# A change to a kernel

A Trainium2 kernel in raw Bass. Each change is traced through the code before it is run; then its result is given, and at the end why.

## The inputs

From the reference program:

~~~python
kernel_name = 'mk_conv_attn_hybrid_d2_conv_nhwc256_r4_418cd7'
~~~

The reference program's inputs, by name, type and shape:

~~~text
x: float32 [32, 56, 56, 64]
L0_conv_kernel: float32 [3, 3, 64, 64]
L1_attn_Wk: float32 [64, 64]
L1_attn_bk: float32 [64]
L1_attn_Wq: float32 [64, 64]
L1_attn_bq: float32 [64]
L1_attn_Wv: float32 [64, 64]
L1_attn_bv: float32 [64]
L1_attn_Wr: float32 [64, 64]
L1_attn_br: float32 [64]
L1_ffn_Wg: float32 [64, 8]
L1_ffn_bg: float32 [8]
L1_ffn_W1: float32 [8, 64, 256]
L1_ffn_b1: float32 [8, 256]
L1_ffn_W2: float32 [8, 256, 64]
L1_ffn_b2: float32 [8, 64]
~~~

## The kernel

This version passes the check below. Parts that the changes do not touch are left out, as marked.

~~~python
from contextlib import ExitStack
import concourse.bass as bass
from concourse import mybir
F32 = mybir.dt.float32
F32R = mybir.dt.float32r
ALU = mybir.AluOpType
ACT = mybir.ActivationFunctionType
AX = mybir.AxisListType
IMAGES, HW, C = 32, 56, 64
PAIRS = IMAGES // 2
TOKENS = HW * HW
J = TOKENS // 64
NB = 7
JB = J // NB
BL = JB * 64
ROWS = HW // NB
TQ, TR = 112, 28
LC = 112
CH = BL // LC
NCH = NB * CH
PADW, PADH = HW + 2, HW + 1
E, HID = 8, 256
NQ = E * HID // 128
HB = 4
EPS = 1e-5
CONV_EPS = 0.001
GROUPS = 64 // 8
NEG = -3.0e38
JG = ((0, 4), (4, 7))
def plan():
    steps = []
    def at(slot, name, *args, behind=0):
        steps.append((round(slot, 3), len(steps), name, args, behind))
    for s in range(NB * NQ):
        b, q = divmod(s, NQ)
        at(s, "ffn", b, q, behind=1)
        if q % 2 == 1:
            at(s, "y", b, q // 2, behind=1)
        if q == 0 and b >= 1:
            at(s + 4.4, "fin", b - 1, behind=1)
    last = NB * NQ
    at(last, "start")
    at(last + .1, "start_wb")
    at(last + .3, "fin", NB - 1, behind=1)
    def second(b, s, behind=0):
        at(s, "ln_a", 1, b, behind=behind)
# ... lines 47 to 72 left out
    for b in range(NB):
# ... lines 74 to 79 left out
        at(s + 2.8, "ln_c", 0, b)
        k, qv0, qv1, qs = (4.1, 4.6, 5.2, 6.3) if b < NB - 1 else (4.1, 4.8, 4.85, 4.9)
        at(s + k, "k", b)
        at(s + qv0, "qv", b, 0)
# ... lines 84 to 96 left out
    for b, s in enumerate((75, 81, 87, 93, 19, 23, 27)):
        second(b, s, behind=int(b >= FIRST_BEHIND))
    for b, s in enumerate((91, 97, 97, 98, 98, 102, 113)):
        at(s, "res", b)
    steps.sort(key=lambda x: (x[0], x[1]))
    return [(name, args, behind) for _, _, name, args, behind in steps]
FIRST_BEHIND = 4
SCHEDULE = plan()
PRE_KINDS = ("tx", "gs", "cv", "yt", "k", "qv", "qb", "kt", "ctx", "m", "out", "xf", "lg", "wt", "fin")
FILLS = [(s[0],) + s[1] for s in SCHEDULE if s[0] in PRE_KINDS]
BEHIND = {(s[0],) + s[1]: s[2] for s in SCHEDULE if s[0] in PRE_KINDS}
FILLS_FIRST = [f for f in FILLS if not BEHIND[f]]
FILLS_LAST = [f for f in FILLS if BEHIND[f]]
assert len(FILLS) % 2 == 0 and len(FILLS_FIRST) % 2 == 0
def build_program(nc, x, conv, Wk, bk, Wq, bq, Wv, bv, Wr, br, Wg, bg, W1, b1, W2, b2, out):
    ctx = ExitStack()
    with ctx:
        def sb(name, shape, dt=F32):
            return ctx.enter_context(nc.sbuf_tensor(name, shape, dt))
        def sem(name):
            return ctx.enter_context(nc.semaphore(name))
# ... lines 118 to 121 left out
        QT = pad_qv[:, 0:NCH * 128].rearrange("p (h k) -> p h k", k=128)
        VT = pad_qv[:, NCH * 128:].rearrange("p (h k) -> p h k", k=128)
        conv_y = sb("conv_y", [128, TOKENS])
        keys = sb("keys", [128, TOKENS])
        ln_x = sb("ln_x", [128, 2, JB, C])
        ln_sq = sb("ln_sq", [128, JB, C])
        ln_s = sb("ln_s", [128, 2, 5, JB])
        Q = sb("Q", [128, 2, BL])
# ... lines 130 to 138 left out
        acc = sb("acc", [128, 2, JB, 64])
        out_sb = sb("out_sb", [128, 2, JB, C])
        W1hi = sb("W1hi", [128, E * HID], F32R)
        W1lo = sb("W1lo", [128, E * HID], F32R)
        W2s = sb("W2s", [128, NQ, C])
        Wg2 = sb("Wg2", [128, 2, E], F32R)
        conv_w = sb("conv_w", [128, 6, C])
        WT4 = sb("WT4", [128, 4, 128])
        sel = sb("sel", [128, E, 128], F32R)
        ident = sb("ident", [128, 128])
        head_mask = sb("head_mask", [128, 128])
        pair_mean = sb("pair_mean", [128, 128])
        pair_diff = sb("pair_diff", [128, 128])
        ctx_m = sb("ctx_m", [128, 128])
        mix = ctx_m
        bqv = sb("bqv", [LC, 256])
        bkr = sb("bkr", [128, 2])
        b1T = sb("b1T", [128, NQ])
        b2T = sb("b2T", [128, E])
        bg_sb = sb("bg_sb", [128, E])
        rev = sb("rev", [128, E])
        bns = sb("bns", [128, 2, NB, 6])
        gn = sb("gn", [128, 20])
        mhalf = sb("mhalf", [128, JB])
        euler = sb("euler", [128, JB])
        kst = sb("kst", [128, NB])
        kred = sb("kred", [128, 3])
        lg = sb("lg", [128, 5, JB, E])
        gs7 = sb("gs7", [128, 9, JB])
        w32 = sb("w32", [128, 2, JB, 32])
        w1_raw = keys[:, 0:E * HID]
        sel_raw = conv_y[:, 0:E * 128].rearrange("p (e m) -> p e m", e=E)
        w_raw = conv_y[:, E * 128:E * 128 + 512].rearrange("p (w m) -> p w m", w=4)
        conv_raw = conv_y[:, 1536:1536 + 384].rearrange("p (w m) -> p w m", w=6)
        conv_abs = conv_y[:, 1920:1920 + 384].rearrange("p (w m) -> p w m", w=6)
        wg_raw = conv_y[:, 2304:2304 + E]
        KT = raw_kt
        psum = ctx.enter_context(nc.psum_tensor("psum", [128, 8, 512], F32))
        PRE0, YBS, FB = 4, (3, 6), 7
        def sems(names):
            return {name: sem(name) for name in names.split()}
        S = sems("weights_loaded consts_pool consts_dve weights_t x_loaded0 x_loaded1 raw_loaded00 raw_loaded01 raw_loaded10 raw_loaded11 "
                 "pre_full0 pre_full1 pre_free0 pre_free1 wb_full wb_free "
                 "h_full h_ready h_used y_free acc_added out_stored0 out_stored1 res_copied "
                 "gn_dve gn_pool ln_dve ln_pool ln_act hi_dve hl_pool qs_dve kmax_dve exp_act qmul_pool "
                 "gate_dve lg_dve gate_pool")
        PER = dict(x_loaded0=16, x_loaded1=16, raw_loaded00=32, raw_loaded01=32, raw_loaded10=32, raw_loaded11=32,
                   wb_full=NB * E, wb_free=NB * E,
                   h_full=2 * NB * NQ, h_ready=2 * NB * NQ, h_used=NB * NQ, y_free=NB * E,
                   acc_added=NB * (E - 1), out_stored0=16 * 4, out_stored1=16 * 3, res_copied=NB,
                   gn_dve=12, gn_pool=1, ln_dve=2 * NB * 5, ln_pool=2 * NB, ln_act=2 * NB, hi_dve=NB, hl_pool=NB,
                   qs_dve=4 * NB, kmax_dve=2, exp_act=2, qmul_pool=NB,
                   gate_dve=20 * NB, lg_dve=NB, gate_pool=NB)
        def at(name, n, c):
            value = n * PER[name] + max(c, 0)
            return S[name], max(value, 0) if isinstance(value, int) else value
        def place(n, fill):
            turn = n + BEHIND[fill]
            before = len(FILLS_FIRST) // 2 + (turn - 1) * (len(FILLS) // 2)
            fills = FILLS
            if isinstance(turn, int) and turn <= 0:
                before, fills = 0, FILLS_FIRST
            elif isinstance(turn, int) and turn == PAIRS:
                fills = FILLS_LAST
            k = fills.index(fill)
            return k % 2, before + k // 2
        def bank_of(n, *fill):
            return psum[:, PRE0 + place(n, fill)[0], :]
        def filled(n, *fill):
            if isinstance(n, int) and n < 0:
                return S["pre_full0"], 0
            bank, before = place(n, fill)
            return S[f"pre_full{bank}"], before + 1
        def empty(n, *fill):
            bank, before = place(n, fill)
            return S[f"pre_free{bank}"], before
        def emptied(n, *fill):
            if isinstance(n, int) and n < 0:
                return S["pre_free0"], 0
            bank, before = place(n, fill)
            return S[f"pre_free{bank}"], before + 1
        def drained(n, *fills, by=None):
            last = {}
            for fill in sorted(fills, key=FILLS.index):
                bank, before = place(n, fill)
                last[bank] = before + 1
            return [(S[f"pre_free{bank}"], value) for bank, value in last.items()
                    if by is None or place(n, by)[0] != bank]
        def latest(kind, n, steps):
            last = {}
            for offset, fill in sorted(steps, key=lambda s: (s[0] + BEHIND[s[1]], FILLS.index(s[1]))):
                if not (isinstance(n, int) and n + offset < 0):
                    bank, before = place(n + offset, fill)
                    last[bank] = before + 1
            return [(S[f"{kind}{bank}"], value) for bank, value in last.items()]
        def all_filled(n, *steps):
            return latest("pre_full", n, steps)
        def all_drained(n, *steps):
            return latest("pre_free", n, steps)
        def pre_free(n, fill):
            return S[f"pre_free{place(n, fill)[0]}"]
        xp = x.rearrange("(n i) h w c -> n i (h w c)", i=2)
        op = out.rearrange("(n i) h w c -> n i (h w c)", i=2)
        def turns(eng, pre, ffn):
            def turn(n, front, back):
                for name, args, behind in SCHEDULE:
                    if (behind and back) or (not behind and front):
                        step = ffn if name in ("ffn", "y", "start", "start_wb") else pre
                        if step is not None:
                            step(n - behind, name, *args)
            turn(0, True, False)
            turn(1, True, True)
            with eng.Fori(2, PAIRS) as n:
                turn(n, True, True)
            turn(PAIRS, False, True)
        block = ctx.enter_context(nc.Block())
        @block.sync
        def _(sp):
            def row(n):
                return n if isinstance(n, int) else bass.ds(n, 1)
            def pre(n, name, *a):
                if name == "tx" and a == (0, 0):
                    if isinstance(n, int) and n == 0:
                        sp.wait_ge(S["consts_dve"], 1)
                    sp.wait_ge(*filled(n - 1, "ctx"))
                    load_raw_at(n, 0, 0)
                    load_raw_at(n, 0, 1)
                if name == "gs":
                    sp.wait_ge(*at("res_copied", n - 1, NB))
                    load_tok_at(n, 0, 0, JB * FIRST_BEHIND)
                if name == "cv" and a == (NB - 1,):
                    sp.wait_ge(*at("ln_dve", n, 0))
                    load_tok_at(n, 1, JB * FIRST_BEHIND, J)
                if name == "raw_free":
                    sp.wait_ge(*filled(n, "tx", 0, 3 if a[1] == 0 else 6))
                    load_raw_at(n, 1, a[1])
                if name == "fin":
                    b = a[0]
                    sp.wait_ge(*emptied(n, "fin", b))
                    dst = op[row(n)]
                    if not isinstance(n, int):
                        dst = dst.rearrange("o i m -> (o i) m")
                    dst = dst.rearrange("i (p j c) -> (i p) j c", p=64, c=C)
                    sp.dma_start(dst[:, JB * b:JB * b + JB, :], out_sb[:, b % 2, :, :]).then_inc(S[f"out_stored{b % 2}"], 16)
            def load_raw_at(n, i, part):
                src = xp[row(n), i]
                if not isinstance(n, int):
                    src = src.rearrange("o m -> (o m)")
                r = slice(16 * part, min(16 * part + 16, TR))
                body = src.rearrange("(q r c) -> q r c", q=TQ, r=TR)
                loaded = S[f"raw_loaded{i}{part}"]
                sp.dma_start(raw_kt[0:TQ, r, 64:128], body[:, r]).then_inc(loaded, 16)
                sp.dma_start(raw_kt[2:TQ, r, 0:64], body[0:TQ - 2, r]).then_inc(loaded, 16)
            def load_tok_at(n, part, j0, j1):
                src = xp[row(n)]
                if not isinstance(n, int):
                    src = src.rearrange("o i m -> (o i) m")
                src = src.rearrange("i (p j c) -> (i p) j c", p=64, c=C)
                sp.dma_start(x_tok[:, j0:j1, :], src[:, j0:j1, :]) \
                    .then_inc(S[f"x_loaded{part}"], 16)
            turns(sp, pre, None)
            sp.wait_ge(*at("out_stored0", PAIRS, 0))
            sp.wait_ge(*at("out_stored1", PAIRS, 0))
        @block.gpsimd
        def _(pool):
            count = 0
            def const(ins):
                nonlocal count
                count += 1
                ins.then_inc(S["consts_pool"], 1)
                pool.wait_ge(S["consts_pool"], count)
            const(pool.memset(ident[:, :], 0.0))
            const(pool.affine_select(out=ident[:, :], in_=ident[:, :], compare_op=ALU.not_equal, fill=1.0,
                                     base=0, pattern=[[-1, 128]], channel_multiplier=1))
            const(pool.memset(head_mask[:, :], 1.0))
            hm = head_mask[:, :].rearrange("p (g k) -> p g k", k=GROUPS)
            const(pool.affine_select(out=hm, in_=hm, compare_op=ALU.is_ge, fill=0.0, base=0,
                                     pattern=[[-GROUPS, 16], [0, GROUPS]], channel_multiplier=1))
            const(pool.affine_select(out=hm, in_=hm, compare_op=ALU.is_ge, fill=0.0, base=GROUPS - 1,
                                     pattern=[[GROUPS, 16], [0, GROUPS]], channel_multiplier=-1))
            const(pool.memset(pair_mean[:, :], 0.0))
            const(pool.memset(pair_diff[:, :], 0.0))
            for m, signs in ((pair_mean, (0.5, 0.5)), (pair_diff, (0.5, -0.5))):
                for half in range(2):
                    for u in range(2):
                        v = m[64:128, 64 * half:64 * half + 64].rearrange("p (g u) -> p g u", u=2)
                        const(pool.affine_select(out=v, in_=v, compare_op=ALU.not_equal, fill=signs[u], base=-u,
                                                 pattern=[[-2, 32], [0, 2]], channel_multiplier=1))
            pool.wait_ge(S["consts_dve"], 2)
            for i in range(2):
                for part in range(2):
                    v = sel_raw[64 * i:64 * i + 64, :, 64 * i:64 * i + 64]
                    const(pool.affine_select(out=v, in_=v, compare_op=ALU.not_equal, fill=1.0, base=-E * part,
                                             pattern=[[-1, E], [0, 64]], channel_multiplier=1))
            assert count == POOL_CONSTS
            def ln_at(layer, b):
                return layer * NB + b
            def pre(n, name, *a):
                if name == "gs_end":
                    pool.wait_ge(*at("gn_dve", n, 6))
                    pool.tensor_tensor(gn[:, 14:16], gn[:, 12:14], mhalf[:, 0:2], ALU.pow).then_inc(S["gn_pool"], 1)
                elif name == "ln_b":
                    k = ln_at(*a)
                    pool.wait_ge(*at("ln_dve", n, 5 * k + 4))
                    pool.tensor_tensor(ln_s[:, k % 2, 4, :], ln_s[:, k % 2, 3, :], mhalf[:, :], ALU.pow) \
                        .then_inc(S["ln_pool"], 1)
                elif name == "hl":
                    b = a[0]
                    k = ln_at(1, b)
                    pool.wait_ge(*at("hi_dve", n, b + 1))
                    pool.tensor_tensor(xhl[:, b % 2, :, 1, :].bitcast(F32R), ln_x[:, k % 2, :, :],
                                       xhl[:, b % 2, :, 0, :], ALU.subtract).then_inc(S["hl_pool"], 1)
                elif name == "qn":
                    b = a[0]
                    pool.wait_ge(*at("qs_dve", n, 2 * NB + 2 * b + 2))
                    q = QT[0:LC, CH * b:CH * b + CH, :].rearrange("p c (g k) -> p (c g) k", k=GROUPS)
                    pool.tensor_tensor(q, q, q_sum[:, b % 2, :].unsqueeze(2).to_broadcast(
                        [LC, CH * 16, GROUPS]), ALU.mult).then_inc(S["qmul_pool"], 1)
                elif name == "gate_b":
                    b = a[0]
                    pool.wait_ge(*at("gate_dve", n, 20 * b + 12))
                    pool.tensor_tensor(gs7[:, 5, :], euler[:, :], gs7[:, 4, :], ALU.pow).then_inc(S["gate_pool"], 1)
            def ffn(n, name, *a):
                if name == "y" and a[1] >= 1:
                    b, e = a
                    pool.wait_ge(*at("y_free", n, b * E + e + 1))
                    pool.wait_ge(*at("acc_added", n, b * (E - 1) + e - 1))
                    s = acc[:, b % 2, :, :].rearrange("p j c -> p (j c)")
                    pool.tensor_tensor(s, s, y_tmp[:, e % 2, :], ALU.add).then_inc(S["acc_added"], 1)
            turns(pool, pre, ffn)
        @block.scalar
        def _(act):
            loads = 0
            def load(dst, src):
                nonlocal loads
                act.dma_start(dst, src, allow_slow_non_contiguous=True).then_inc(S["weights_loaded"], 16)
                loads += 1
            act.wait_ge(S["consts_dve"], 2)
            for i in range(2):
                h = slice(64 * i, 64 * i + 64)
                for w, mat in enumerate((Wq, Wv, Wk, Wr)):
                    load(w_raw[h, w, h], mat)
                load(w1_raw[h, :].rearrange("d (e h) -> d e h", e=E), W1.rearrange("e d h -> d e h"))
                load(wg_raw[h, :], Wg)
                load(bkr[h, 0:1], bk.rearrange("(c o) -> c o", o=1))
                load(bkr[h, 1:2], br.rearrange("(c o) -> c o", o=1))
                load(b2T[h, :], b2.rearrange("e c -> c e"))
                load(bqv[:, h], bq.unsqueeze(0).to_broadcast([LC, 64]))
                load(bqv[:, 128 + 64 * i:192 + 64 * i], bv.unsqueeze(0).to_broadcast([LC, 64]))
                load(conv_raw[h, 0:3, :], conv[i].rearrange("x ci co -> ci x co"))
            load(conv_raw[64:128, 3:6, :], conv[2].rearrange("x ci co -> ci x co"))
            load(W2s[:, :, :], W2.rearrange("e (k p) c -> p (e k) c", p=128))
            load(b1T[:, :], b1.rearrange("e (k p) -> p (e k)", p=128))
            load(bg_sb[:, :], bg.unsqueeze(0).to_broadcast([128, E]))
            assert loads == WEIGHT_LOADS
            def pre(n, name, *a):
# ... lines 395 to 399 left out
                elif name == "tx":
                    i, g = a
                    src = bank_of(n, name, *a)
                    used = [(-1, ("qb", NB - 1)), (-1, ("ctx",))] if a == (0, 0) else []
                    for full in all_filled(n, (0, fill), *used):
                        act.wait_ge(*full)
                    dst = xpad[:, i, 0:HW, 1:1 + HW].rearrange("p r (h q) -> p r h q", h=2)[:, :, :, 4 * g:4 * g + 4]
                    act.copy(dst, src[:, 0:448].rearrange("p (k r h) -> p r h k", k=4, h=2)) \
                        .then_inc(pre_free(n, (name,) + a), 1)
                elif name == "cv":
                    b = a[0]
                    src = bank_of(n, name, b)
                    used = [(-1, ("yt", NB - 1, 1))] if b == 0 else []
                    for full in all_filled(n, (0, fill), *used):
                        act.wait_ge(*full)
                    act.activation(conv_y[:, BL * b:BL * b + BL], src[:, 0:BL], ACT.Relu) \
                        .then_inc(pre_free(n, (name,) + a), 1)
                elif name == "qb":
                    b = a[0]
                    for full in all_filled(n, (0, fill), *([(0, ("out", b - 2))] if b >= 2 else [])):
                        act.wait_ge(*full)
                    src = bank_of(n, name, b)
# ... lines 422 to 437 left out
            def wb(n, b, e):
                act.wait_ge(*at("wb_full", n, b * E + e + 1))
                act.wait_ge(*at("y_free", n, b * E + e - 1))
                act.copy(wb_sb[:, e % 2, :], psum[:, FB, 0:BL]).then_inc(S["wb_free"], 1)
            def gelu(n, s):
                if isinstance(n, int) and n == 0 and s == 0:
                    act.wait_ge(S["weights_loaded"], 16 * WEIGHT_LOADS)
                act.wait_ge(*at("h_used", n, s + 1 - HB))
                for i in range(2):
                    k = 2 * s + i
                    act.wait_ge(*at("h_full", n, k + 1))
                    act.activation(h_sb[:, s % HB, i, :], psum[:, k % 3, 0:BL], ACT.Gelu,
                                   bias=b1T[:, s % NQ:s % NQ + 1]).then_inc(S["h_ready"], 1)
            def ffn(n, name, *a):
# ... lines 452 to 455 left out
                if name == "ffn":
                    b, q = a
                    s = b * NQ + q
                    if s + 1 < NB * NQ:
                        gelu(n, s + 1)
                    if q % 2 == 0 and (b, q // 2) != (NB - 1, E - 1):
                        x = b * E + q // 2 + 1
                        wb(n, x // E, x % E)
            turns(act, pre, ffn)
        @block.tensor
        def _(pe):
            pe.wait_ge(S["consts_pool"], POOL_CONSTS)
            def prepare_weights():
                pe.wait_ge(S["weights_loaded"], 16 * WEIGHT_LOADS)
                for w in range(4):
                    ins = pe.transpose(psum[:, 0, 128 * w:128 * w + 128], w_raw[:, w, :], ident[:, :])
                ins.then_inc(S["weights_t"], 1)
                pe.wait_ge(S["consts_dve"], DVE_CONSTS)
            def pre(n, name, *a):
                if name not in PRE_KINDS:
                    return
                if name == "gs" and isinstance(n, int) and n == 0:
                    prepare_weights()
                dst, full = bank_of(n, name, *a), S[f"pre_full{place(n, (name,) + a)[0]}"]
                pe.wait_ge(*empty(n, name, *a))
                if name == "tx":
# ... lines 482 to 484 left out
                    for r in range(4):
                        ins = pe.transpose(dst[:, TQ * r:TQ * r + TQ], raw_kt[0:TQ, 4 * g + r, :],
                                           ident[0:TQ, 0:TQ])
                elif name == "gs":
                    pe.wait_ge(*at("gn_dve", n, 4))
                    pe.matmul(dst[:, 0:4], pair_mean[:, :], gn[:, 0:4], start=True, stop=True)
                    ins = pe.matmul(dst[:, 4:8], pair_diff[:, :], gn[:, 0:4], start=True, stop=True)
                elif name == "cv":
                    b = a[0]
                    last_row = min(ROWS * b + ROWS, HW - 1)
                    pe.wait_ge(*at("gn_dve", n, 9 + last_row // 14))
                    for t in range(6):
                        r0, dx = ROWS * b + t // 3, t % 3
                        for i in range(2):
                            ins = pe.matmul(dst[64 * i:64 * i + 64, 0:BL], conv_w[:, t, :],
                                            xpad[:, i, r0:r0 + ROWS, dx:dx + HW], start=(t == 0), stop=(t == 5))
                elif name == "yt":
# ... lines 502 to 505 left out
                    for j in range(*JG[g]):
                        o = 128 * (j - JG[g][0])
                        if o == 0:
                            ins = pe.matmul(dst[0:64, o:o + 128], cols[:, JB * b + j, :], ident[:, :],
                                            start=True, stop=True)
                        else:
                            ins = pe.transpose(dst[0:64, o:o + 128], cols[:, JB * b + j, :], ident[:, :])
                elif name == "k":
                    b = a[0]
                    pe.wait_ge(*at("ln_dve", n, 5 * b + 5))
                    ins = pe.matmul(dst[:, 0:BL], WT4[:, 2, :], ln_x[:, b % 2, :, :].rearrange("p j c -> p (j c)"),
                                    start=True, stop=True)
                elif name == "qv":
# ... lines 519 to 521 left out
                    for c in range(2):
                        o = LC * (2 * g + c)
                        ins = pe.matmul(dst[0:LC, 256 * c:256 * c + 256], t[:, o:o + LC],
                                        WT4[:, 0:2, :].rearrange("p w m -> p (w m)"), start=True, stop=True)
                elif name == "qb":
                    b = a[0]
                    pe.wait_ge(*at("qmul_pool", n, b + 1))
                    for c in range(CH):
                        ins = pe.transpose(dst[:, LC * c:LC * c + LC], QT[0:LC, CH * b + c, :],
                                           ident[0:LC, 0:LC])
                elif name == "kt":
                    b = a[0]
                    pe.wait_ge(*at("exp_act", n, 1))
                    for c in range(CH):
                        o = BL * b + LC * c
                        ins = pe.transpose(dst[0:LC, 128 * c:128 * c + 128], keys[:, o:o + LC], ident[:, :])
                elif name == "ctx":
                    for free in drained(n, ("kt", NB - 2), ("kt", NB - 1), by=(name,) + a):
                        pe.wait_ge(*free)
                    for c in range(NCH):
                        ins = pe.matmul(dst[:, 0:128], VT[0:LC, c, :], KT[0:LC, c, :],
                                        start=(c == 0), stop=(c == NCH - 1))
                elif name == "m":
                    for free in drained(n, ("ctx",), by=(name,) + a):
                        pe.wait_ge(*free)
                    ins = pe.matmul(dst[:, 0:128], ctx_m[:, :], WT4[:, 3, :], start=True, stop=True)
                elif name == "out":
                    b = a[0]
                    for free in drained(n, ("m",), ("qb", b), by=(name,) + a):
                        pe.wait_ge(*free)
                    ins = pe.matmul(dst[:, 0:BL], mix[:, :], Q[:, b % 2, :], start=True, stop=True)
                elif name == "xf":
                    b, g = a
                    pe.wait_ge(*at("hl_pool", n, b + 1))
                    for j in range(*JG[g]):
                        o = 128 * (j - JG[g][0])
                        ins = pe.transpose(dst[:, o:o + 128], xhl[:, b % 2, j, :, :].rearrange("p a c -> p (a c)"),
                                           ident[:, :])
                elif name == "lg":
# ... lines 561 to 566 left out
                elif name == "wt":
                    b, g = a
                    pe.wait_ge(*at("gate_dve", n, 20 * b + 20))
                    for j in range(*JG[g]):
                        o = 128 * (j - JG[g][0])
                        ins = pe.transpose(dst[0:32, o:o + 128], w32[:, b % 2, j, :], ident[:, :])
                elif name == "fin":
                    b = a[0]
                    pe.wait_ge(*at("acc_added", n, (E - 1) * (b + 1)))
                    sums = acc[:, b % 2, :, :].rearrange("p j t -> p (j t)")
                    for j in range(0, JB, 2):
# ... lines 578 to 594 left out
            def wb(n, b, e):
                pe.wait_ge(*at("wb_free", n, b * E + e))
                if e == 0:
                    for free in drained(n, ("wt", b, 0), ("wt", b, 1)):
                        pe.wait_ge(*free)
                pe.matmul(psum[:, FB, 0:BL], sel[:, e, :], wT[:, JB * b:JB * b + JB, :], start=True, stop=True) \
                    .then_inc(S["wb_full"], 1)
# ... lines 602 to 623 left out
        def _(dve):
            count = 0
            def const(ins, hold=True):
                nonlocal count
                count += 1
                ins.then_inc(S["consts_dve"], 1)
                if hold:
                    dve.wait_ge(S["consts_dve"], count)
# ... lines 632 to 638 left out
            const(dve.memset(wT[:, :, :].bitcast(F32), 0.0))
            dve.wait_ge(S["consts_pool"], POOL_CONSTS)
            const(dve.tensor_copy(sel[:, :, :], sel_raw))
            def prepare_weights():
# ... lines 643 to 661 left out
                def done(ins):
                    ins.then_inc(S["ln_dve"], 1)
# ... lines 664 to 688 left out
            def gate(n, name, b):
                steps = {"gate_a": 0, "gate_b": 5, "gate_c": 12, "gate_d": 18}[name]
                def done(ins):
                    nonlocal steps
                    steps += 1
                    ins.then_inc(S["gate_dve"], 1)
                    dve.wait_ge(*at("gate_dve", n, 20 * b + steps))
                def each(k):
                    return gs7[:, k, :].unsqueeze(2).to_broadcast([128, JB, E])
# ... lines 698 to 707 left out
                elif name == "gate_b":
                    done(dve.scalar_tensor_tensor(rest, one, NEG, logits, ALU.mult, ALU.add))
                    done(dve.tensor_reduce(gs7[:, 2, :], rest, AX.X, ALU.max))
                    done(dve.tensor_tensor(t, rest, each(2), ALU.is_equal))
# ... lines 712 to 715 left out
                elif name == "gate_c":
                    dve.wait_ge(*at("gate_pool", n, b + 1))
                    done(dve.tensor_scalar(gs7[:, 6, :], gs7[:, 5, :], 1.0, None, ALU.add))
                    done(dve.reciprocal(gs7[:, 7, :], gs7[:, 6, :]))
                    done(dve.tensor_tensor(gs7[:, 8, :], gs7[:, 5, :], gs7[:, 7, :], ALU.mult))
                    done(dve.tensor_tensor(one, one, each(7), ALU.mult))
                    done(dve.tensor_tensor(two, two, each(8), ALU.mult))
                    done(dve.tensor_tensor(t, one, two, ALU.add))
                else:
                    if b >= 2:
                        dve.wait_ge(*filled(n, "wt", b - 2, 1))
                    else:
                        dve.wait_ge(*filled(n - 1, "wt", 6 - b, 1))
                    hi = w32[:, b % 2, :, 0:E]
                    done(dve.tensor_copy(hi.bitcast(F32R), t))
                    done(dve.tensor_tensor(w32[:, b % 2, :, E:2 * E].bitcast(F32R), t, hi, ALU.subtract))
            def pre(n, name, *a):
                if name == "gs" and isinstance(n, int) and n == 0:
                    prepare_weights()
                if name in ("ln_a", "ln_b", "ln_c"):
# ... lines 736 to 741 left out
                if name == "stats":
# ... lines 743 to 745 left out
                    if k < 3:
                        for r in range(3 * k, min(3 * k + 3, NB)):
                            ins = dve.bn_stats(bns[:, i, r, :], xpad[:, i, ROWS * r:ROWS * r + ROWS, 1:1 + HW])
                        if k == 2:
                            ins.then_inc(S["gn_dve"], 1)
                    else:
                        dve.memset(xpad[:, i, :, 0:1], 0.0)
                        dve.memset(xpad[:, i, :, PADW - 1:PADW], 0.0)
# ... lines 754 to 761 left out
                elif name == "gs_end":
                    dve.wait_ge(*emptied(n, "gs"))
                    means = gn[:, 4:8].rearrange("p (i s) -> p i s", s=2)
                    diffs = gn[:, 8:12].rearrange("p (i s) -> p i s", s=2)
                    v = gn[:, 12:14]
                    dve.tensor_tensor(v, diffs[:, :, 0], diffs[:, :, 0], ALU.mult).then_inc(S["gn_dve"], 1)
                    dve.wait_ge(*at("gn_dve", n, 5))
                    dve.scalar_tensor_tensor(v, v, EPS, means[:, :, 1], ALU.add, ALU.add).then_inc(S["gn_dve"], 1)
                elif name == "norm":
                    if a[0] == 0:
# ... lines 772 to 775 left out
                    for i in range(2):
                        part = xpad[:, i, 14 * a[0]:14 * a[0] + 14, 1:1 + HW]
                        ins = dve.tensor_scalar(part, part, gn[:, 14 + i:15 + i], gn[:, 16 + i:17 + i],
                                                ALU.mult, ALU.add)
                    ins.then_inc(S["gn_dve"], 1)
                    if a[0] == 0:
                        dve.wait_ge(*at("gn_dve", n, 8))
                        dve.memset(xpad[0:64, :, 0:1, 1:1 + HW], 0.0).then_inc(S["gn_dve"], 1)
                elif name == "yt":
# ... lines 785 to 787 left out
                    src = bank_of(n, name, b, g)
                    if g == 0 and b in (0, FIRST_BEHIND):
                        dve.wait_ge(*at(f"x_loaded{int(b > 0)}", n, 16))
                    for i in range(2):
                        h = slice(64 * i, 64 * i + 64)
                        t = x_tok[h, JB * b + j0:JB * b + j1, :]
                        part = src[0:64, 0:128 * (j1 - j0)].rearrange("p (j m) -> p j m", m=128)[:, :, h]
                        ins = dve.tensor_tensor(t, part, t, ALU.add)
                    ins.then_inc(pre_free(n, fill), 1)
                elif name == "k":
                    b = a[0]
                    dve.wait_ge(*filled(n, name, b))
                    src = bank_of(n, name, b)
                    dve.tensor_scalar(keys[:, BL * b:BL * b + BL], src[:, 0:BL], bkr[:, 0:1], None,
                                      ALU.add, ALU.max, accum_out=kst[:, b:b + 1]).then_inc(pre_free(n, fill), 1)
                elif name == "qv":
                    b, g = a
# ... lines 805 to 809 left out
                    dve.tensor_tensor(QT[0:LC, c0:c0 + 2, :], part[:, :, 0, :],
                                      bias[:, 0, :].unsqueeze(1).to_broadcast([LC, 2, 128]), ALU.add)
                    dve.tensor_tensor(VT[0:LC, c0:c0 + 2, :], part[:, :, 1, :],
                                      bias[:, 1, :].unsqueeze(1).to_broadcast([LC, 2, 128]), ALU.add) \
                        .then_inc(pre_free(n, fill), 1)
                elif name == "qs":
# ... lines 816 to 820 left out
                    dve.wait_ge(*at("qs_dve", n, 2 * b + 1))
                    dve.tensor_tensor(q, q, q_max[:, :].unsqueeze(2).to_broadcast([LC, CH * 16, GROUPS]),
                                      ALU.subtract).then_inc(S["qs_dve"], 1)
                elif name == "hl":
# ... lines 825 to 827 left out
                    if b >= 2:
                        dve.wait_ge(*filled(n, "xf", b - 2, 1))
                    else:
                        dve.wait_ge(*filled(n - 1, "xf", 6, 1))
                    dve.tensor_copy(xhl[:, b % 2, :, 0, :].bitcast(F32R), ln_x[:, k % 2, :, :]) \
                        .then_inc(S["hi_dve"], 1)
                elif name == "res":
                    b = a[0]
                    for free in all_drained(n, (-1, ("fin", b)), (0, ("out", b))):
                        dve.wait_ge(*free)
                    js = slice(JB * b, JB * b + JB)
                    dve.tensor_copy(res[:, js, :], x_tok[:, js, :]).then_inc(S["res_copied"], 1)
                elif name == "kmax":
                    for free in drained(n, ("k", NB - 2), ("k", NB - 1)):
# ... lines 842 to 850 left out
                elif name == "qn":
# ... lines 852 to 854 left out
                    q = QT[0:LC, CH * b:CH * b + CH, :].rearrange("p c (g k) -> p (c g) k", k=GROUPS)
                    dve.tensor_reduce(q_sum[:, b % 2, :], q, AX.X, ALU.add).then_inc(S["qs_dve"], 1)
                    dve.wait_ge(*at("qs_dve", n, 2 * NB + 2 * b + 1))
                    dve.reciprocal(q_sum[:, b % 2, :], q_sum[:, b % 2, :]).then_inc(S["qs_dve"], 1)
# ... lines 859 to 865 left out
                elif name == "m":
                    dve.wait_ge(*filled(n, name))
                    src = bank_of(n, name)
                    dve.wait_ge(*at("kmax_dve", n, 2))
                    dve.tensor_scalar(mix[:, :], src[:, 0:128], kred[:, 2:3], None, ALU.mult).then_inc(pre_free(n, fill), 1)
                elif name == "out":
                    b = a[0]
                    dve.wait_ge(*filled(n, name, b))
                    src = bank_of(n, name, b)
                    t = x_tok[:, JB * b:JB * b + JB, :].rearrange("p j c -> p (j c)")
                    dve.scalar_tensor_tensor(t, src[:, 0:BL], bkr[:, 1:2], t, ALU.add, ALU.add) \
                        .then_inc(pre_free(n, fill), 1)
                elif name == "lg":
                    b = a[0]
                    dve.wait_ge(*filled(n, name, b))
                    src = bank_of(n, name, b)
                    both = src[:, 0:2 * JB * E].rearrange("p (j a e) -> p j a e", a=2, e=E)
                    dve.tensor_tensor(lg[:, 4, :, :], both[:, :, 0, :],
                                      bg_sb[:, :].unsqueeze(1).to_broadcast([128, JB, E]), ALU.add) \
                        .then_inc(S["lg_dve"], 1)
                    dve.wait_ge(*at("lg_dve", n, b + 1))
                    dve.tensor_tensor(lg[:, 0, :, :], both[:, :, 1, :], lg[:, 4, :, :], ALU.add) \
                        .then_inc(pre_free(n, fill), 1)
                elif name == "wt":
                    b, g = a
                    j0, j1 = JG[g]
                    dve.wait_ge(*filled(n, name, b, g))
                    src = bank_of(n, name, b, g)
                    dve.wait_ge(*at("wb_full", n - 1, E * (b + 1)))
                    for i in range(2):
                        h = slice(64 * i, 64 * i + 64)
                        part = src[0:32, 0:128 * (j1 - j0)].rearrange("p (j m) -> p j m", m=128)[:, :, h]
                        ins = dve.tensor_copy(wT[64 * i:64 * i + 32, JB * b + j0:JB * b + j1, :], part)
                    ins.then_inc(pre_free(n, fill), 1)
                elif name == "fin":
                    b = a[0]
                    dve.wait_ge(*filled(n, name, b))
                    src = bank_of(n, name, b)
                    dve.wait_ge(*at("res_copied", n, b + 1))
                    dve.wait_ge(*at(f"out_stored{b % 2}", n, 16 * (b // 2)))
                    for i in range(2):
                        h = slice(64 * i, 64 * i + 64)
                        for odd in range(2):
                            part = src[64 * odd:64 * odd + 64, :].rearrange("p (j m) -> p j m", m=128)
                            ins = dve.tensor_tensor(out_sb[h, b % 2, odd:JB:2, :],
                                                    part[:, 0:(JB + 1 - odd) // 2, h],
                                                    res[h, JB * b + odd:JB * b + JB:2, :], ALU.add)
                    ins.then_inc(pre_free(n, fill), 1)
            def ffn(n, name, *a):
                if name == "y":
                    b, e = a
                    dve.wait_ge(*at("h_used", n, NQ * b + 2 * e + 2))
                    dve.wait_ge(*at("wb_free", n, b * E + e + 1))
                    if e == 0:
                        if b >= 2:
                            dve.wait_ge(*filled(n, "fin", b - 2))
                        else:
                            dve.wait_ge(*filled(n - 1, "fin", NB - 1 - b))
                        dst = acc[:, b % 2, :, :].rearrange("p j c -> p (j c)")
                    else:
                        prev = (E - 1) * b + e - 2 if e >= 3 else (E - 1) * b
                        dve.wait_ge(*at("acc_added", n, prev))
                        dst = y_tmp[:, e % 2, :]
                    dve.scalar_tensor_tensor(dst, psum[:, YBS[e % 2], 0:BL], b2T[:, e:e + 1], wb_sb[:, e % 2, :],
                                             ALU.add, ALU.mult).then_inc(S["y_free"], 1)
            turns(dve, pre, ffn)
WEIGHT_LOADS = 2 * 12 + 4
POOL_CONSTS = 5 + 2 + 8 + 4
DVE_CONSTS = 6 + E + 1 + 4 + 6 + 1
_INS = ['x', 'L0_conv_kernel', 'L1_attn_Wk', 'L1_attn_bk', 'L1_attn_Wq', 'L1_attn_bq', 'L1_attn_Wv', 'L1_attn_bv',
        'L1_attn_Wr', 'L1_attn_br', 'L1_ffn_Wg', 'L1_ffn_bg', 'L1_ffn_W1', 'L1_ffn_b1', 'L1_ffn_W2', 'L1_ffn_b2']
def kernel(**inputs):
    import numpy as np
    import concourse.bacc as bacc
    from concourse import mybir as mb
    from concourse.bass_utils import run_bass_kernel_spmd
    nc = bacc.Bacc("TRN2", target_bir_lowering=False, num_devices=1)
    arrays, args = {}, []
    for name in _INS:
        a = np.ascontiguousarray(inputs[name])
        arrays[f"in_{name}"] = a
        args.append(nc.dram_tensor(f"in_{name}", a.shape, mb.dt.from_np(a.dtype), kind="ExternalInput").ap())
    args.append(nc.dram_tensor("out_0", (IMAGES, HW, HW, C), mb.dt.float32, kind="ExternalOutput").ap())
    build_program(nc, *args)
    r = run_bass_kernel_spmd(nc, [arrays], core_ids=[0])
    return r.results[0]["out_0"]
~~~

## The check

Each version is built for the chip and then run in the instruction-level simulator with its race detector on. The run must end, and the outputs must be finite and agree with the reference within bounds. A version can fail by a data race, a semaphore race, a deadlock, NaN or inf, wrong values, a read of memory that it has not written, or a refusal by the build. The simulator fills memory that was never written with NaN and refuses most reads of bytes that still belong to an earlier tile.

## Change 1, to the kernel above

~~~diff
--- before.py
+++ after.py
@@ -166,6 +166,8 @@
         lg = sb("lg", [128, 5, JB, E])
         gs7 = sb("gs7", [128, 9, JB])
         w32 = sb("w32", [128, 2, JB, 32])
+        row_of = sb("row_of", [128, J], mybir.dt.uint32)
+        row_step = sb("row_step", [128, 1], mybir.dt.uint32)
         w1_raw = keys[:, 0:E * HID]
         sel_raw = conv_y[:, 0:E * 128].rearrange("p (e m) -> p e m", e=E)
         w_raw = conv_y[:, E * 128:E * 128 + 512].rearrange("p (w m) -> p w m", w=4)
@@ -181,11 +183,11 @@
                  "pre_full0 pre_full1 pre_free0 pre_free1 wb_full wb_free "
                  "h_full h_ready h_used y_free acc_added out_stored0 out_stored1 res_copied "
                  "gn_dve gn_pool ln_dve ln_pool ln_act hi_dve hl_pool qs_dve kmax_dve exp_act qmul_pool "
-                 "gate_dve lg_dve gate_pool")
+                 "gate_dve lg_dve gate_pool idx_pool stores_begun")
         PER = dict(x_loaded0=16, x_loaded1=16, raw_loaded00=32, raw_loaded01=32, raw_loaded10=32, raw_loaded11=32,
                    wb_full=NB * E, wb_free=NB * E,
                    h_full=2 * NB * NQ, h_ready=2 * NB * NQ, h_used=NB * NQ, y_free=NB * E,
-                   acc_added=NB * (E - 1), out_stored0=16 * 4, out_stored1=16 * 3, res_copied=NB,
+                   acc_added=NB * (E - 1), out_stored0=16 * 4 * JB, out_stored1=16 * 3 * JB, idx_pool=1, res_copied=NB,
                    gn_dve=12, gn_pool=1, ln_dve=2 * NB * 5, ln_pool=2 * NB, ln_act=2 * NB, hi_dve=NB, hl_pool=NB,
                    qs_dve=4 * NB, kmax_dve=2, exp_act=2, qmul_pool=NB,
                    gate_dve=20 * NB, lg_dve=NB, gate_pool=NB)
@@ -238,7 +240,7 @@
         def pre_free(n, fill):
             return S[f"pre_free{place(n, fill)[0]}"]
         xp = x.rearrange("(n i) h w c -> n i (h w c)", i=2)
-        op = out.rearrange("(n i) h w c -> n i (h w c)", i=2)
+        out_rows = out.rearrange("n h w c -> (n h w) c")
         def turns(eng, pre, ffn):
             def turn(n, front, back):
                 for name, args, behind in SCHEDULE:
@@ -272,14 +274,6 @@
                 if name == "raw_free":
                     sp.wait_ge(*filled(n, "tx", 0, 3 if a[1] == 0 else 6))
                     load_raw_at(n, 1, a[1])
-                if name == "fin":
-                    b = a[0]
-                    sp.wait_ge(*emptied(n, "fin", b))
-                    dst = op[row(n)]
-                    if not isinstance(n, int):
-                        dst = dst.rearrange("o i m -> (o i) m")
-                    dst = dst.rearrange("i (p j c) -> (i p) j c", p=64, c=C)
-                    sp.dma_start(dst[:, JB * b:JB * b + JB, :], out_sb[:, b % 2, :, :]).then_inc(S[f"out_stored{b % 2}"], 16)
             def load_raw_at(n, i, part):
                 src = xp[row(n), i]
                 if not isinstance(n, int):
@@ -330,6 +324,8 @@
                     v = sel_raw[64 * i:64 * i + 64, :, 64 * i:64 * i + 64]
                     const(pool.affine_select(out=v, in_=v, compare_op=ALU.not_equal, fill=1.0, base=-E * part,
                                              pattern=[[-1, E], [0, 64]], channel_multiplier=1))
+            const(pool.iota(row_of[:, :], [[1, J]], base=0, channel_multiplier=J))
+            const(pool.iota(row_step[:, :], [[0, 1]], base=2 * TOKENS, channel_multiplier=0))
             assert count == POOL_CONSTS
             def ln_at(layer, b):
                 return layer * NB + b
@@ -354,6 +350,22 @@
                     q = QT[0:LC, CH * b:CH * b + CH, :].rearrange("p c (g k) -> p (c g) k", k=GROUPS)
                     pool.tensor_tensor(q, q, q_sum[:, b % 2, :].unsqueeze(2).to_broadcast(
                         [LC, CH * 16, GROUPS]), ALU.mult).then_inc(S["qmul_pool"], 1)
+                elif name == "fin":
+                    b = a[0]
+                    if b == 0:
+                        pool.wait_ge(*at("idx_pool", n, 0))
+                    pool.wait_ge(*emptied(n, "fin", b))
+                    pool.sem_inc(S["stores_begun"], 1)
+                    for j in range(JB):
+                        pool.indirect_dma_start(
+                            out_rows, bass.IndirectOffsetOnAxis(ap=row_of[:, JB * b + j:JB * b + j + 1], axis=0),
+                            out_sb[:, b % 2, j, :], None) \
+                            .then_inc(S[f"out_stored{b % 2}"], 16)
+                    if b == NB - 1:
+                        pool.wait_ge(*at("out_stored0", n + 1, 0))
+                        pool.wait_ge(*at("out_stored1", n + 1, 0))
+                        pool.tensor_tensor(row_of[:, :], row_of[:, :], row_step[:, :].to_broadcast([128, J]), ALU.add) \
+                            .then_inc(S["idx_pool"], 1)
                 elif name == "gate_b":
                     b = a[0]
                     pool.wait_ge(*at("gate_dve", n, 20 * b + 12))
@@ -902,7 +914,7 @@
                     dve.wait_ge(*filled(n, name, b))
                     src = bank_of(n, name, b)
                     dve.wait_ge(*at("res_copied", n, b + 1))
-                    dve.wait_ge(*at(f"out_stored{b % 2}", n, 16 * (b // 2)))
+                    dve.wait_ge(*at(f"out_stored{b % 2}", n, 16 * JB * (b // 2)))
                     for i in range(2):
                         h = slice(64 * i, 64 * i + 64)
                         for odd in range(2):
@@ -930,7 +942,7 @@
                                              ALU.add, ALU.mult).then_inc(S["y_free"], 1)
             turns(dve, pre, ffn)
 WEIGHT_LOADS = 2 * 12 + 4
-POOL_CONSTS = 5 + 2 + 8 + 4
+POOL_CONSTS = 5 + 2 + 8 + 4 + 2
 DVE_CONSTS = 6 + E + 1 + 4 + 6 + 1
 _INS = ['x', 'L0_conv_kernel', 'L1_attn_Wk', 'L1_attn_bk', 'L1_attn_Wq', 'L1_attn_bq', 'L1_attn_Wv', 'L1_attn_bv',
         'L1_attn_Wr', 'L1_attn_br', 'L1_ffn_Wg', 'L1_ffn_bg', 'L1_ffn_W1', 'L1_ffn_b1', 'L1_ffn_W2', 'L1_ffn_b2']
~~~

### Trace

1. The hunks in order:
   - `row_of` [128, 49] and `row_step` [128, 1] are added in uint32.
   - Semaphores `idx_pool` and `stores_begun` are added.
   - `PER` for `out_stored0/1` is multiplied by JB = 7, and `idx_pool=1` is added.
   - `op` gives way to `out_rows`.
   - SP loses its `fin` wait and store.
   - Pool gains two iotas, and a `fin` step with seven indirect stores and an index update.
   - The DVE wait on `out_stored` is scaled by JB.
   - `POOL_CONSTS` grows by 2.

2. Space and counts. `row_of` takes 196 bytes per partition and `row_step` 4. The total cannot be formed, because some allocations are left out, and the growth is small. Two semaphores join roughly forty listed ones, against the 256 on the core, of which some are reserved. Pool constants number 5 + 2 + 8 + 4 + 2 = 21, and the two new `const(...)` calls stand before `assert count == POOL_CONSTS`. PE and DVE wait for 21, and the iotas need nothing from either engine beyond `pool.wait_ge(S["consts_dve"], 2)`, which was already ahead of them.

3. Are the row numbers right? `row_of[p, k] = 49p + k`. With p = 64i + t this is 3136i + 49t + k, and TOKENS = 3136, so image i of the pair starts at the right row. The old store sent partition (i p), column j to element (p j c) of image i, which is the same row. For b = 3, j = 2 the column is 23, and the source is `out_sb[:, 1, 2, :]`, 64 floats per partition against 64-float rows. The maximum for pair 0 is 127·49 + 48 = 6271. After the update, 6272 is added, which is where pair 1 begins. Pair 15 ends at 100351, the last of 100352 rows. The update after pair 15 makes rows that no store uses.

4. Is the integer add exact? Both inputs and the output are uint32 on GpSimd, and the Trainium skill's GPSIMD page says that such a 32-bit integer add is exact there. The values are also below 2^24. `row_step[:, :].to_broadcast([128, J])` repeats a [128, 1] value along the free dimension, and its bytes come from the second iota. Both iotas are waited on through `const`, so their writes are complete before anything reads them.

5. Index reuse. Could the update overwrite indices while stores still use them? At b = 6, pool waits `at("out_stored0", n + 1, 0)` and the same for `out_stored1`. For n = 0 these are 448 and 336. Blocks 0, 2, 4, 6 give 4·7·16 = 448; blocks 1, 3, 5 give 3·7·16 = 336. So all 49 stores have landed. For n = 7 the values are 3584 and 2688; for n = 15 they are 7168 and 5376, the same totals as SP's final waits. Before the next pair's stores, `pool.wait_ge(*at("idx_pool", n, 0))` needs n updates: 0 for pair 0, 1 for pair 1, 15 for pair 15. The write-to-read order on Pool is therefore a real semaphore wait.

6. Shared store semaphores. Seven DMAs are in flight on one semaphore, so partial counts could mislead a wait. DVE at b = 2 waits for 112 on `out_stored0`. The next stores on that semaphore are issued only after `emptied(n, "fin", 2)`, which follows that DVE wait. Hence only the seven stores of block 0 can supply the 112, and all 16 increments of each are required. At b = 4 the value is 224, at b = 6 it is 336, and at b = 3 and 5 `out_stored1` needs 112 and 224. For b = 0 of pair n the value is 448n. No wait falls inside a group of seven.

7. Data in `out_sb`. The DVE fin puts its increment on the last of four adds, and pool waits on it by `emptied` before the stores. DVE does not write that half again before the scaled wait. The indirect stores of different j and b read disjoint columns of `row_of` and write distinct rows: index 49p + k is unique across p and k. The writes are therefore disjoint in DRAM by actual address. A detector that took each scatter as covering all of `out_rows` would see overlaps, but the real bytes do not overlap.

8. Does a blocked Pool close a cycle? Pool now waits at `fin` for DVE, which waits for PE, which waits `acc_added` at 7(b + 1). Fin of block b - 1 is at slot 16b + 4.4, and its last `y` is at slot 16b - 1, so Pool issued those adds earlier in its own order. Fin 6 is at 112.3, after slot 111. DVE's `res_copied` wait is met by its own `res` steps of the previous turn. Its `out_stored` waits name stores that Pool issued in earlier fin steps. Pool's new drain at b = 6 depends on DMAs already issued. The printed waits on Pool, such as `gate_pool`, `qmul_pool` and `hl_pool`, come from entries of the same schedule. Some slots and part of the PE look-ahead are left out; no printed line puts a needed Pool entry after a fin that depends on it.

9. What went with SP's removed wait? `gs` still waits `res_copied` before `x_tok` is reloaded. `tx` still waits for `ctx` of n - 1, and `raw_free` for its tx fills. The second token load comes after the same turn's `gs` wait on SP. None of these loads took its protection from the fin wait. SP's final waits still cover all outputs.

10. Legality. `indirect_dma_start(out, out_offset, in_, in_offset)` is called in that order, and indirect DMA belongs to GPSIMD per the Trainium skill's DMA page. Source and destination are both fp32, in SBUF and DRAM. That page warns that repeated destination indices lose writes; step 7 shows that none repeat. `pool.sem_inc(S["stores_begun"], 1)` increments a semaphore on which nothing waits, so no wait can be met early; it reaches 112.

11. Weighing. The riskiest new access is the in-place rewrite of `row_of`, closed by the two `out_stored` waits before it and the `idx_pool` wait after it. What remains is how the detector treats overlapping scatter ranges, and the left-out schedule lines. The forecast is a pass.

Verdict before the run: it passes the check (chance of passing: 77 in 100).

### Result

The version passed the check. It also gave the right result on a Trainium2 chip.

## Why change 1 passed

A near version failed with a data race:

~~~text
RaceCondition: Single-core race (core 0)
WRITE(row_of) without proper synchronization with prior op READ(row_of) that updates out_stored1 to 240, but this WRITE only waited on out_stored1 >= 224.
Prior Instruction I-591 :  PL DMACopy out=[dt.float32@out_0_set:[[64, 100352], [1, 64]]] in=[dt.float32@out_sb_set+448:[[896, 128], [1, 64]], dt.uint32@row_of_set+35:[[49, 128], [1, 1]], R[Pool_last_index_589]] queue=qPoolDynamic mode=Copy oob_is_err=True cce_op=AluOpType.bypass single_packet=False ant_dge_precooked=False  update:S[out_stored1]+=16
[cut]
~~~

From that version to this one:

~~~diff
--- before.py
+++ after.py
@@ -184,9 +184,9 @@
                  "h_full h_ready h_used y_free acc_added out_stored0 out_stored1 res_copied "
                  "gn_dve gn_pool ln_dve ln_pool ln_act hi_dve hl_pool qs_dve kmax_dve exp_act qmul_pool "
-                 "gate_dve lg_dve gate_pool idx_pool idx_read stores_begun")
+                 "gate_dve lg_dve gate_pool idx_pool stores_begun")
         PER = dict(x_loaded0=16, x_loaded1=16, raw_loaded00=32, raw_loaded01=32, raw_loaded10=32, raw_loaded11=32,
                    wb_full=NB * E, wb_free=NB * E,
                    h_full=2 * NB * NQ, h_ready=2 * NB * NQ, h_used=NB * NQ, y_free=NB * E,
-                   acc_added=NB * (E - 1), out_stored0=16 * 4 * JB, out_stored1=16 * 3 * JB, idx_pool=1, idx_read=1, res_copied=NB,
+                   acc_added=NB * (E - 1), out_stored0=16 * 4 * JB, out_stored1=16 * 3 * JB, idx_pool=1, res_copied=NB,
                    gn_dve=12, gn_pool=1, ln_dve=2 * NB * 5, ln_pool=2 * NB, ln_act=2 * NB, hi_dve=NB, hl_pool=NB,
                    qs_dve=4 * NB, kmax_dve=2, exp_act=2, qmul_pool=NB,
@@ -358,11 +358,11 @@
                     pool.sem_inc(S["stores_begun"], 1)
                     for j in range(JB):
-                        last = b == NB - 1 and j == JB - 1
                         pool.indirect_dma_start(
                             out_rows, bass.IndirectOffsetOnAxis(ap=row_of[:, JB * b + j:JB * b + j + 1], axis=0),
-                            out_sb[:, b % 2, j, :], None, engine_sem=S["idx_read"] if last else None) \
+                            out_sb[:, b % 2, j, :], None) \
                             .then_inc(S[f"out_stored{b % 2}"], 16)
                     if b == NB - 1:
-                        pool.wait_ge(*at("idx_read", n, 1))
+                        pool.wait_ge(*at("out_stored0", n + 1, 0))
+                        pool.wait_ge(*at("out_stored1", n + 1, 0))
                         pool.tensor_tensor(row_of[:, :], row_of[:, :], row_step[:, :].to_broadcast([128, J]), ALU.add) \
                             .then_inc(S["idx_pool"], 1)
~~~

The fragile access is Pool's in-place rewrite of `row_of`, whose columns the 49 indirect stores of a pair read as their row numbers. At `b == NB - 1` Pool first waits `at("out_stored0", n + 1, 0)` and `at("out_stored1", n + 1, 0)`. For pair 0 these are 448 and 336: 28 and 21 stores, 16 each. Both totals need every increment, so every index read is finished before the add. `pool.wait_ge(*at("idx_pool", n, 0))` then holds the next pair's stores until the new indices are written.

The near version replaced both waits by `idx_read`, attached through `engine_sem` to the last store only. Its message names the pair: the rewrite against I-591, which reads `row_of` at offset 35. Column 35 is block 5, j = 0, and the source offset 448 is half 1, j = 0. Blocks 1 and 3 bring `out_stored1` to 224, so I-591 brings it to 240. The 224 is likely inherited through `emptied` from the DVE's wait at block 5. The rule, from the message and in line with the DMA skill page, is that a DMA's own semaphore at its full count shows its completion; here the `engine_sem` signal `idx_read` did not count. What `engine_sem` marks on the chip is not printed, and no chip run of the near version is given.

The trace in hindsight. The forecast was right. Step 5 decided it: it recounted 448 and 336 as the whole of a pair's stores and found the `idx_pool` wait on the other side of the rewrite. Step 6 supports it by showing that no wait falls inside a group of seven. Step 8 rested partly on left-out PE and schedule lines, and step 9's order of the second token load after `gs` also rests on slots not printed. The pass settles, for this simulator, step 7's doubt about scatters that each name all of `out_0`, and step 8's doubt about a cycle; the chip run gave the right result too.

To carry over. When a kernel rewrites in place the index tile of indirect DMAs, check that the rewrite is ordered behind the completion of every DMA that reads the tile, for example by waits for the full completion count on each semaphore those DMAs use, and that the next DMAs wait for the rewrite.
